# A change to a kernel

A Trainium2 kernel in raw Bass. Each change is traced through the code before it is run; then its result is given, and at the end why.

## The inputs

From the reference program:

~~~python
kernel_name = 'mk_gnn_resnorm_d1_gnn_r32_35d9a3'
~~~

The reference program's inputs, by name, type and shape:

~~~text
x: float32 [3125, 128]
src: int32 [53125]
dst: int32 [53125]
edge_attr_64: float32 [53125, 64]
L0_gnn_W1: float32 [320, 128]
L0_gnn_b1: float32 [128]
L0_gnn_W2: float32 [128, 128]
L0_gnn_b2: float32 [128]
L0_gnn_Wg: float32 [256, 128]
L0_gnn_bg: float32 [128]
L0_gnn_Wt: float32 [256, 128]
L0_gnn_bt: float32 [128]
L0_gnn_gamma: float32 [128]
L0_gnn_beta: float32 [128]
~~~

## The kernel

This version passes the check below. Parts that the changes do not touch are left out, as marked.

~~~python
from contextlib import ExitStack
import numpy as np
import concourse.bass as bass
from concourse import mybir
ALU = mybir.AluOpType
ACT = mybir.ActivationFunctionType
AX = mybir.AxisListType
F32 = mybir.dt.float32
I32 = mybir.dt.int32
F32R = mybir.dt.float32r
BF16 = mybir.dt.bfloat16
U16 = mybir.dt.uint16
P = 128
D = 128
DE = 64
WIN = 64
EPS = 1e-5
NG = 4
GT = 4
TILES = NG * GT
LAG = 2
CLOSE = 3
# ... lines 23 to 29 stand in the diff
    blocks = -(-n_nodes // P)
    iters = -(-n_edges // (TILES * P))
    assert iters - LAG == blocks - 1 and iters >= 6
    return blocks, iters * TILES, iters
def gnn_kernel(nc, x, xT, src_pt, dst_pt, dst_flat, base_tab, open_tab, efT,
               W1, b1, W2T, b2, Wg, bg, Wt, bt, gamma, beta, out):
    N = out.shape[0]
    NP = x.shape[0]
    NB, NT, ITERS = shapes(N, dst_pt.shape[1] * P)
    FINAL = ITERS - 1
# ... lines 40 to 43 left out
    LAST = NB - 1
    LAST_S = 1
    NS = 2
    OWN = 3
    NQ = len(PICKED)
    PC = GT - 1
    HALF = NB // 2
    with ExitStack() as ctx:
        def sb(name, shape, dt=F32):
            return ctx.enter_context(nc.sbuf_tensor(name, shape, dt))
        def ps(name, shape):
            return ctx.enter_context(nc.psum_tensor(name, shape, F32))
        def sem(name):
            return ctx.enter_context(nc.semaphore(name))
# ... lines 58 to 61 left out
        x_all = sb("x_all", [P, NB, D])
# ... lines 63 to 75 left out
        beta_bc = sb("beta_bc", [P, D])
# ... lines 77 to 124 left out
        xb = [sb(f"xb{s}", [P, D]) for s in range(NS)]
        scaled = [sb(f"scaled{s}", [P, D]) for s in range(NS)]
        ysum = [sb(f"ysum{s}", [P, D]) for s in range(NS)]
        stats = [sb(f"stats{s}", [P, 6]) for s in range(NS)]
        mvs = sb("mvs", [P, 2, 2])
        nhv = sb("nhv", [P, 2])
        yi = sb("yi", [P, 2], I32)
        ysq = sb("ysq", [P, 2])
        yst = sb("yst", [P, 2])
        rstd = sb("rstd", [P, 2])
        mv_one = sb("mv_one", [P, 2])
        nhv_one = sb("nhv_one", [P, 1])
# ... lines 137 to 142 stand in the diff
        sef = sb("sef", [DE, P])
        sgath = sb("sgath", [P, 2, D])
        sh = sb("sh", [P, D])
        shift = sb("shift", [P, 1])
        soh = sb("soh", [P, P])
        pre = [ps(f"pre{j}", [P, GT * D]) for j in range(NG)]
        pagg = [ps(f"pagg{r}", [P, 512]) for r in range(SUMS)]
        pnx = ps("pnx", [P, 512])
        pna = ps("pna", [P, 512])
        pflag = pagg[1]
# ... lines 153 to 200 left out
        cnt_half = sem("cnt_half")
        cnt_kept = sem("cnt_kept")
        vec_split = sem("vec_split")
        bias_in = sem("bias_in")
        cnt_ready = sem("cnt_ready")
        oh_ready = sem("oh_ready")
        pre_done = sem("pre_done")
        sum_done = sem("sum_done")
        h_ready = sem("h_ready")
# ... lines 210 to 215 stand in the diff
        node_x_mm = sem("node_x_mm")
        node_mm = sem("node_mm")
        xg_ready = sem("xg_ready")
        gt_ready = sem("gt_ready")
        th_ready = sem("th_ready")
        upd_ready = sem("upd_ready")
        chain = [sem(f"chain{s}") for s in range(NS)]
        cblk_ready = sem("cblk_ready")
        out_ready = sem("out_ready")
# ... lines 225 to 231 left out
        g_sum = sem("g_sum")
        g_h = sem("g_h")
        g_shift = sem("g_shift")
        g_oh = sem("g_oh")
        g_mm = sem("g_mm")
        g_added = sem("g_added")
        block = ctx.enter_context(nc.Block())
        def first(b):
            return isinstance(b, int) and b == 0
# ... lines 241 to 246 stand in the diff
            up, jj = divmod(j + d, NG)
            ii = i + up if up else i
            if isinstance(ii, int) and not 0 <= ii < ITERS:
                return None
            return ii, jj
        def out_buffer(b):
            return oblk_end[b - (LAST + 1 - OWN)] if isinstance(b, int) and b > LAST - OWN else oblk
        def closed(i, back=0):
            b = i - (LAG + back)
            return None if isinstance(b, int) and b < 0 else b
        def run_iterations(eng, body, between={}):
            for i in range(LAG + 3):
# ... lines 259 to 269 stand in the diff
            if j not in PICKED:
                return i * (16 * GT) + 16 * GT
            if isinstance(i, int):
                return 16 * sum(gathers(k, j) for k in range(i + 1))
            return i * (16 * PC) + 16 * (OPENING * GT - (OPENING - 1) * PC)
        def load_edges(eng, i, j):
            e0 = (i * TILES + j * GT) * P
            eng.dma_start(dstb[DE:P, j, :],
                          dst_flat[0:1, bass.ds(e0, GT * P)].to_broadcast([WIN, GT * P])).then_inc(edges_in[j], 16)
            eng.dma_start(lhs[0:DE, j, :], efT[:, bass.ds(e0, GT * P)]).then_inc(edges_in[j], 16)
        def load_base(eng, i, j):
            return eng.value_load(base_i[0:1, bass.ds(i * NG + j, 1)], min_val=0, max_val=N)
        def out_store(eng, b):
            eng.wait_ge(out_ready, b + 1)
            if isinstance(b, int) and b == LAST:
                eng.dma_start(out[b * P:N, :], out_buffer(b)[0:ROWS_LAST, :]).then_inc(out_done, 16)
            else:
                eng.dma_start(out[bass.ds(b * P, P), :], out_buffer(b)[:, :]).then_inc(out_done, 16)
        def loop_blocks(eng, stage):
            stage(0)
            with eng.Fori(1, NB - 1) as b:
# ... lines 291 to 293 left out
        def _(sp):
# ... lines 295 to 310 left out
            def load_sources(i, j):
                q = PICKED.index(j)
                if not (isinstance(i, int) and i == OPENING):
                    take_waits(sp)
                    sp.wait_ge(pick_ready[q], i - OPENING)
                sp.dma_start(srcb[q][:, :],
                             src16_d[bass.ds(i, 1), q * P:(q + 1) * P].to_broadcast([P, P])).then_inc(srcb_in[q], 16)
            def block_load(b, s=0):
                if not first(b) and s == 0:
                    sp.wait_ge(node_x_mm, b)
                sent = blk_in[s]
                sp.dma_start(xT_blk[s][:, :], xT[:, bass.ds(b * P, P)]).then_inc(sent, 16)
                sp.dma_start(x_all[:, bass.ds(b, 1), :].rearrange("p a f -> p (a f)"),
                             x[bass.ds(b * P, P), :]).then_inc(sent, 16)
            def body(i):
                for j in range(NG):
                    if not first(i):
                        sp.wait_ge(pre_done, i * NG + (j - NG + 1))
                    if is_picked(i, j + 1):
                        load_sources(i, j + 1)
                    base = load_base(sp, i, j)
                    if not first(i):
                        load_edges(sp, i, j)
                    if first(i) and j == 0:
                        sp.wait_ge(pdst_out, 16 * len(STORES))
                    sp.dma_start(win[DE:P, j, :], pdst_d[bass.ds(base, WIN), :]).then_inc(window_in[j], 16)
                    if j == 1 and closed(i, 1) is not None:
                        block_load(closed(i, 1))
# ... lines 339 to 342 left out
            with sp.If(bad_v == 0):
                run_iterations(sp, body)
                block_load(LAST - 1)
                block_load(LAST, LAST_S)
                for b in range(LAST - 3, LAST + 1):
                    out_store(sp, b)
            with sp.Else():
                def load_tile(t):
                    if not isinstance(t, int):
                        sp.wait_ge(g_pre, t)
                    sp.dma_start(sef[:, :], efT[:, bass.ds(t * P, P)]).then_inc(g_ef, 16)
                load_tile(0)
                with sp.Fori(1, NT) as t:
# ... lines 356 to 359 left out
        def _(pool):
# ... lines 361 to 363 left out
            for j in range(NG):
                for c in range(GT):
                    nc.gpsimd.indirect_dma_start(
                        out=gath[:, j, c, :], out_offset=None, in_=x,
                        in_offset=bass.IndirectOffsetOnAxis(ap=src_i[:, j * GT + c:j * GT + c + 1], axis=0)
# ... lines 369 to 371 left out
            def body(i):
                if first(i):
                    return
                for j in range(NG):
                    if isinstance(i, int) and i == 1:
                        pool.wait_ge(idx_ready, 1)
                        pool.wait_ge(turn_done, j + 1)
                    else:
                        pool.wait_ge(idx_ready, i * NG + (j + 2 - 2 * NG))
                        pool.wait_ge(sum_done, i * NG + (j + 1 - 2 * NG))
                        take_waits(pool)
                    for c in range(gathers(i, j)):
                        nc.gpsimd.indirect_dma_start(
# ... lines 385 to 392 stand in the diff
                    pool.wait_ge(g_idx, t + 1)
                    if not isinstance(t, int):
                        pool.wait_ge(g_sum, t)
                        take_waits(pool)
                    for c, table in enumerate((psrc_d, pdst_d)):
                        nc.gpsimd.indirect_dma_start(
                            out=sgath[:, c, :], out_offset=None, in_=table,
                            in_offset=bass.IndirectOffsetOnAxis(ap=sidx[:, c:c + 1], axis=0)).then_inc(g_gath, 16)
                gather_tile(0)
                with pool.Fori(1, NT) as t:
                    gather_tile(t)
        @block.scalar
        def _(act):
# ... lines 406 to 419 left out
            def load_weights():
# ... lines 421 to 426 left out
                act.dma_start(beta_bc[:, :], beta.to_broadcast([P, D])).then_inc(bc_in, 16)
# ... lines 428 to 443 left out
            def stage_copy(b, s, m):
                if not first(m):
                    act.wait_ge(node_mm, b)
                nc.scalar.activation(ablk[s][:, :], aggcnt[:, 0, bass.ds(b * P, P)], ACT.Copy).then_inc(ablk_ready, 1)
# ... lines 448 to 452 left out
            def stage_tanh(b, s, m):
                act.wait_ge(gt_ready, b + 1)
                if not first(m):
                    act.wait_ge(upd_ready, b)
                nc.scalar.activation(th[s][:, :], gt[s][:, :], ACT.Tanh).then_inc(th_ready, 1)
            def onehot_T(i, j):
                act.wait_ge(edges_in[j], i * 32 + 32)
                nc.scalar.activation(lhs[DE:P, j, :], dstb[DE:P, j, :], ACT.Abs,
                                     bias=base_col[DE:P, bass.ds(i * NG + j, 1)]).then_inc(away_ready, 1)
# ... lines 462 to 464 left out
            def next_idx(i, j):
                act.wait_ge(gath_in[j], gathered(i, j))
                nc.scalar.activation(idx[:, j, :], src_i[:, bass.ds(i * TILES + (TILES + j * GT), GT)],
# ... lines 468 to 477 left out
                nc.scalar.activation(cnt_use[DE:P, j, 0:1], cnt_win[DE:P, j:j + 1], ACT.Copy).then_inc(cnt_half, 1)
                act.wait_ge(cnt_half, i * NG + (j + 1))
                nc.scalar.activation(cnt_use[DE:P, j, 1:2], cnt_use[DE:P, j, 0:1], ACT.Identity,
                                     bias=cnt_win[DE:P, j:j + 1], scale=-1.0).then_inc(cnt_kept, 1)
            def body(i):
                for j in range(NG):
                    if not (isinstance(i, int) and (i in (0, FINAL) or i == 1 and j == 0)):
                        next_idx(i, j)
                    if isinstance(i, int) and i == FINAL and j == CLOSE:
# ... lines 487 to 492 stand in the diff
                    if j == CLOSE and closed(i) is not None:
                        act.wait_ge(added, i * NG + CLOSE)
                        stage_copy(*in_turn(closed(i)))
                    if first(i) and j == NG - 1:
                        next_idx(1, 0)
                    if near(i, j, 3) and not first(near(i, j, 3)[0]):
                        onehot_T(*near(i, j, 3))
                    if j == 3 and closed(i) is not None:
                        stage_xg(*in_turn(closed(i)))
                    if j == 0 and closed(i, 1) is not None:
                        stage_tanh(*in_turn(closed(i, 1)))
                    if j == 1 and closed(i, 3) is not None:
                        out_store(act, closed(i, 3))
                    if isinstance(i, int) and i == 2 and j == 1:
                        place_bias()
            with act.If(bad_v == 0):
                act.wait_ge(psrc_sb, NCH)
                nc.scalar.activation(parts[:, 0, :, :], pst[:, 0, :, :], ACT.Copy).then_inc(part_ready[0], 1)
                for j in range(NG):
                    onehot_T(0, j)
                load_weights()
# ... lines 514 to 520 stand in the diff
                stage_tanh(*ENDING)
            with act.Else():
                load_weights()
                halve()
                keep_fold()
                place_bias()
                def idx_tile(t):
                    if not isinstance(t, int):
                        act.wait_ge(g_gath, 32 * t)
                    nc.scalar.activation(sidx[:, 0:1], src_i[:, bass.ds(t, 1)], ACT.Copy).then_inc(g_idx_half, 1)
                    nc.scalar.activation(sidx[:, 1:2], dst_i[:, bass.ds(t, 1)], ACT.Copy).then_inc(g_idx, 1)
                    act.wait_ge(g_sum, t + 1)
                    if not isinstance(t, int):
# ... lines 534 to 536 left out
                with act.Fori(1, NT) as t:
                    idx_tile(t)
                act.wait_ge(g_added, NT * NB)
                def stage(b):
                    stage_copy(*in_turn(b))
                    stage_xg(*in_turn(b))
                    stage_tanh(*in_turn(b))
# ... lines 544 to 546 left out
        def _(pe):
# ... lines 548 to 578 left out
            def node_x(b, s, m):
                pe.wait_ge(blk_in[s], m * 32 + 32)
# ... lines 581 to 583 left out
            def node_bias(b, s, m):
                if isinstance(b, int):
# ... lines 586 to 590 left out
            def node_agg(b, s, m):
                if isinstance(b, int):
                    pe.wait_ge(fold_ready, 2)
                pe.wait_ge(ablk_ready, b + 1)
                if not first(m):
                    pe.wait_ge(gt_ready, b)
                nc.tensor.matmul(pa[s][:, 0:2 * D], lhsT=ablk[s][:, :], rhs=w2a[:, :],
                                 start=True, stop=True).then_inc(node_mm, 1)
            def pre_products(i, j):
# ... lines 600 to 606 left out
                if is_picked(i, j):
                    if isinstance(i, int) and i == OPENING:
                        for k in range(PIECES):
                            pe.wait_ge(part_ready[k], 1)
                    pe.wait_ge(pick_ready[PICKED.index(j)], i - (OPENING - 1))
# ... lines 612 to 614 left out
            def picked_rows(j, lo, hi):
                for b in range(lo, hi):
                    for k in range(PIECES):
                        mm = nc.tensor.matmul(pre[j][:, PC * D:(PC + 1) * D], lhsT=pick[PICKED.index(j)][:, b, :],
# ... lines 619 to 655 left out
            def body(i):
                for j in range(NG):
                    if near(i, j, -1):
                        agg_products(*near(i, j, -1))
                    if j == 0 and closed(i, 1) is not None:
                        node_agg(*in_turn(closed(i, 1)))
                    if near(i, j, 1) and is_picked(*near(i, j, 1)):
                        picked_rows((j + 1) % NG, HALF, NB).then_inc(pre_done, 1)
                    if near(i, j, 2) and not first(near(i, j, 2)[0]):
                        pre_products(*near(i, j, 2))
                    if j == 3 and closed(i) is not None:
                        node_x(*in_turn(closed(i)))
                        node_bias(*in_turn(closed(i)))
            with pe.If(bad_v == 0):
                pe.wait_ge(prep, PREP)
                for j in range(NG):
                    turn_rows(j)
                    if j == 1:
                        pe.wait_ge(pdst_sb, NCH)
                    if j > 0:
                        first_rows(j - 1)
                first_rows(NG - 1)
                for j in range(NG):
                    first_products(j)
                run_iterations(pe, body, {1: fold})
# ... lines 681 to 688 stand in the diff
                def sum_tile(t):
                    pe.wait_ge(g_ef, t * 16 + 16)
                    if not isinstance(t, int):
                        pe.wait_ge(g_sum, t)
                    nc.tensor.matmul(pre[0][:, 0:D], lhsT=sef[:, :], rhs=win[0:DE, 0, :],
                                     start=True, stop=True).then_inc(g_pre, 1)
                    pe.wait_ge(g_h, t + 1)
                    take_waits(pe)
                    with pe.Fori(0, NB) as b:
                        pe.wait_ge(g_oh, t * NB + b + 1)
# ... lines 699 to 702 left out
                with pe.Fori(1, NT) as t:
                    sum_tile(t)
                def stage(b):
                    node_x(*in_turn(b))
                    node_bias(*in_turn(b))
                    node_agg(*in_turn(b))
                loop_blocks(pe, stage)
        @block.vector
        def _(dve):
            def done(n):
# ... lines 713 to 718 stand in the diff
            nc.vector.tensor_copy(node_f[:, :], node_i[:, :]).then_inc(prep, 1)
            done(3)
            nc.vector.tensor_scalar(node_p[:, :], node_f[:, :], -1.0, float(WIN), ALU.mult, ALU.add).then_inc(prep, 1)
            nc.vector.tensor_scalar(ident[:, :], iota_f[:, :], node_f[:, 0:1], float(WIN), ALU.add,
                                    ALU.is_equal).then_inc(prep, 1)
            dve.wait_ge(src_in, 16)
            for q in range(NQ):
                nc.vector.tensor_copy(src_f[:, q, :], src_i[:, :].rearrange("p (i t) -> p i t", t=TILES)
                                      [:, :, PICKED[q] * GT + PC]).then_inc(srcf_ready, 1)
            done(4)
            nc.vector.tensor_scalar(node_ids[:, :, :], iota_f[:, 0:NB].rearrange("p (b a) -> p b a", a=1)
                                    .to_broadcast([P, NB, P]), float(P), node_p[:, 0:1], ALU.mult,
                                    ALU.add).then_inc(prep, 1)
# ... lines 732 to 745 left out
            nc.vector.tensor_scalar(base_col[:, :], base_f[:, :], -1.0, node_f[:, 0:1], ALU.mult,
                                    ALU.add).then_inc(prep, 1)
# ... lines 748 to 760 left out
            nc.vector.tensor_reduce(bad[:, 3:4], bad[:, 0:3], AX.X, ALU.add).then_inc(bad_ready, 1)
            for n in range(2 * NCH):
# ... lines 763 to 765 left out
                    nc.vector.tensor_copy(src16[:, :], pflag[0:ITERS, P:(1 + NQ) * P]).then_inc(src16_ready, 1)
                    dve.wait_ge(b1_in, 16)
                lo, hi = n % NCH * XCH, min((n % NCH + 1) * XCH, NB)
                bk = banks[n % len(banks)][:, 0:(hi - lo) * D].rearrange("p (b f) -> p b f", f=D)
                dve.wait_ge(tab_mm, n + 1)
                if n < NCH:
                    nc.vector.tensor_copy(pst[:, 0, lo:hi, :], bk).then_inc(psrc_sb, 1)
                else:
                    b1v = b1_bc[:, :].rearrange("p (a f) -> p a f", a=1).to_broadcast([P, hi - lo, D])
# ... lines 775 to 787 stand in the diff
            def count_rows(b, s, m):
                if not first(m):
                    dve.wait_ge(node_x_mm, b)
                blk = bass.ds(b * P, P)
                nc.vector.tensor_scalar(cblk[s][HI:LO + 1, :], aggcnt[HI:LO + 1, 1, blk], 1.0, None,
                                        ALU.max).then_inc(cnt_ready, 1)
                nc.vector.tensor_scalar(cblk[s][SOME:SOME + PIECES, :], aggcnt[SOME:SOME + PIECES, 1, blk], 0.0, None,
                                        ALU.is_gt).then_inc(cnt_ready, 1)
                dve.wait_ge(cnt_ready, b * 2 + 2)
# ... lines 797 to 807 left out
                dve.wait_ge(vec_split, 3)
                nc.vector.tensor_tensor(vec_parts[:, 2, :], vec_rest[:, :], vec_parts[:, 1, :],
                                        ALU.subtract).then_inc(vec_split, 1)
            def gate_sum(b, s, m, per=CHAIN):
                dve.wait_ge(xg_ready, b + 1)
                nc.vector.reciprocal(rcp[s][:, :], px[s][:, 2 * D:2 * D + 1]).then_inc(chain[s], 1)
                after(s, m, 1, per)
                dve.wait_ge(node_mm, b + 1)
                if not first(m):
# ... lines 817 to 831 stand in the diff
                nc.vector.scalar_tensor_tensor(out=upd[s][:, :], in0=mix[s][:, :], scalar=0.5,
                                               in1=th[s][:, D:2 * D], op0=ALU.mult, op1=ALU.add).then_inc(upd_ready, 1)
                dve.wait_ge(upd_ready, b + 1)
                nc.vector.bn_stats(stats[s][:, :], upd[s][:, :]).then_inc(chain[s], 1)
                after(s, m, AT_MOM1 + 1, per)
                if not isinstance(b, int):
                    take_waits(dve)
                nc.vector.bn_aggr(mvs[:, 0, :], stats[s][:, :]).then_inc(chain[s], 1)
            def rsqrt_pair(s, m, per=CHAIN):
                after(s, m, AT_RSTD, per)
                nc.vector.tensor_scalar(nhv[:, :], mvs[:, :, 1], EPS, -0.5, ALU.add, ALU.mult).then_inc(chain[s], 1)
                after(s, m, AT_RSTD + 1, per)
                nc.vector.tensor_scalar(yi[:, :], nhv[:, :].bitcast(I32), -0.5, MAGIC,
                                        ALU.mult, ALU.add).then_inc(chain[s], 1)
                for step in range(NEWTON):
                    y = rstd[:, :] if step else yi[:, :].bitcast(F32)
                    after(s, m, AT_RSTD + 2 + 3 * step, per)
                    nc.vector.tensor_tensor(ysq[:, :], y, y, ALU.mult).then_inc(chain[s], 1)
                    after(s, m, AT_RSTD + 3 + 3 * step, per)
                    nc.vector.tensor_tensor(yst[:, :], ysq[:, :], nhv[:, :], ALU.mult).then_inc(chain[s], 1)
# ... lines 852 to 868 stand in the diff
            def norm_out(b, s, mv, y):
                if out_buffer(b) is oblk and not first(b):
                    dve.wait_ge(out_done, b * 16)
                nc.vector.tensor_scalar(out_buffer(b)[:, :], ysum[s][:, :], mv, y, ALU.subtract,
                                        ALU.mult).then_inc(out_ready, 1)
            def norm_one(b, s, m, per):
                after(s, m, CHAIN, per)
                nc.vector.tensor_scalar(nhv_one[:, :], mv_one[:, 1:2], EPS, -0.5, ALU.add, ALU.mult).then_inc(chain[s], 1)
                after(s, m, CHAIN + 1, per)
                nc.vector.tensor_scalar(yi_one[:, :], nhv_one[:, :].bitcast(I32), -0.5, MAGIC,
                                        ALU.mult, ALU.add).then_inc(chain[s], 1)
                for step in range(NEWTON):
                    y = rstd_one[:, :] if step else yi_one[:, :].bitcast(F32)
                    after(s, m, CHAIN + 2 + 2 * step, per)
                    nc.vector.scalar_tensor_tensor(out=yst_one[:, :], in0=y, scalar=y, in1=nhv_one[:, :],
                                                   op0=ALU.mult, op1=ALU.mult).then_inc(chain[s], 1)
                    after(s, m, CHAIN + 3 + 2 * step, per)
                    nc.vector.scalar_tensor_tensor(out=rstd_one[:, :], in0=yst_one[:, :], scalar=1.5, in1=y,
                                                   op0=ALU.add, op1=ALU.mult).then_inc(chain[s], 1)
                after(s, m, CHAIN_ONE, per)
                norm_out(b, s, mv_one[:, 0:1], rstd_one[:, :])
            def prepare(i, j):
# ... lines 891 to 893 left out
                r0 = (rel[:, bass.ds(i * TILES + j * GT, GT)].rearrange("p (k a) -> p k a", a=1)
                      .to_broadcast([P, GT, WIN]))
                nc.vector.tensor_tensor(onehot[:, j, :, :], i0, r0, ALU.is_equal).then_inc(oh_ready, 1)
            def add_rows(i, j):
# ... lines 898 to 900 left out
                nc.vector.tensor_tensor(z, z, gath[:, j, 0:gathers(i, j), :], ALU.add).then_inc(sum_done, 1)
            def pick_sources(i, j):
                q = PICKED.index(j)
                dve.wait_ge(srcb_in[q], i * 16 - 16 * (OPENING - 1))
# ... lines 905 to 910 left out
            def add_window(i, j, base):
                dve.wait_ge(agg_done, i * NG + (j + 1))
                if not (first(i) and j == 0):
                    dve.wait_ge(added, i * NG + j)
                w = aggcnt[:, :, bass.ds(base, WIN)]
                nc.vector.tensor_tensor(w, w, pagg[j % SUMS][:, 0:2 * WIN]
                                        .rearrange("p (a w) -> p a w", w=WIN), ALU.add).then_inc(added, 1)
            def norm_pair(b):
                rsqrt_pair(0, b)
# ... lines 920 to 925 stand in the diff
                    if isinstance(i, int) and i == FINAL and j == CLOSE:
                        return
                    if not first(i):
                        add_rows(i, j)
                    back = near(i, j, -1)
                    if back:
                        base = load_base(dve, *back)
                    if near(i, j, 1):
                        prepare(*near(i, j, 1))
                    if back:
                        add_window(*back, base)
                    if first(i) and j == 0:
                        dve.wait_ge(part_ready[1], 1)
                        nc.vector.tensor_tensor(parts[:, 2, :, :], rest, parts[:, 1, :, :],
                                                ALU.subtract).then_inc(part_ready[2], 1)
                    if j == CLOSE and closed(i) is not None:
                        dve.wait_ge(added, i * NG + CLOSE)
                        count_rows(*in_turn(closed(i)))
                    if near(i, j, NG) and is_picked(*near(i, j, NG)):
                        pick_sources(*near(i, j, NG))
                    if j == 0 and closed(i, 1) is not None:
                        gate_sum(*in_turn(closed(i, 1)))
                    if j == 1 and closed(i, 1) is not None:
                        mix_in(*in_turn(closed(i, 1)))
                    if j == 2 and closed(i, 1) is not None:
                        norm_pair(closed(i, 1))
                    if j == 3 and closed(i, 1) is not None:
                        moments_out(*in_turn(closed(i, 1)), mvs[:, 1, :])
            def close_last():
                add_window(FINAL, CLOSE - 1, load_base(dve, FINAL, CLOSE - 1))
# ... lines 956 to 982 stand in the diff
                    dve.wait_ge(turn_done, j + 1)
                    nc.vector.tensor_copy(h[:, j, :, :], turned[j % len(turned)][:, :]
                                          .rearrange("p (c f) -> p c f", f=D)).then_inc(rowsT_ready, 1)
                    if j == 1:
                        dve.wait_ge(part_ready[0], 1)
                        dve.wait_ge(tab_mm, 2 * NCH)
                        nc.vector.tensor_tensor(rest, pst[:, 0, :, :], parts[:, 0, :, :],
                                                ALU.subtract).then_inc(rest_ready, 1)
                dve.wait_ge(zero_ready, 2)
                run_iterations(dve, body, {2: split_bias})
                close_last()
            with dve.Else():
                def sum_tile(t):
                    dve.wait_ge(g_pre, t + 1)
                    dve.wait_ge(g_gath, t * 32 + 32)
                    if not isinstance(t, int):
                        dve.wait_ge(g_h, t)
                    nc.vector.tensor_tensor(pre[1][:, 0:D], pre[0][:, 0:D], sgath[:, 0, :], ALU.add).then_inc(g_sum0, 1)
                    dve.wait_ge(g_sum0, t + 1)
                    nc.vector.tensor_tensor(pre[1][:, 0:D], pre[1][:, 0:D], sgath[:, 1, :], ALU.add).then_inc(g_sum, 1)
                    if not isinstance(t, int):
                        dve.wait_ge(g_oh, t * NB)
                    nc.vector.tensor_copy(shift[:, :], dst_f[:, bass.ds(t, 1)]).then_inc(g_shift, 1)
                    with dve.Fori(0, NB) as b:
                        dve.wait_ge(g_shift, t * (NB + 1) + b + 1)
                        nc.vector.tensor_scalar(soh[:, :], iota_f[:, :], shift[:, 0:1], None,
                                                ALU.is_equal).then_inc(g_oh, 1)
                        dve.wait_ge(g_oh, t * NB + b + 1)
                        nc.vector.tensor_scalar(shift[:, :], shift[:, :], float(P), None,
                                                ALU.subtract).then_inc(g_shift, 1)
                        dve.wait_ge(g_mm, t * NB + b + 1)
                        w = aggcnt[:, 0:2, bass.ds(b * P, P)]
                        nc.vector.tensor_tensor(w, w, pagg[0][:, 0:2 * P].rearrange("p (a w) -> p a w", a=2),
                                                ALU.add).then_inc(g_added, 1)
                    dve.wait_ge(g_added, t * NB + NB)
                dve.wait_ge(zero_ready, 2)
                split_bias()
                sum_tile(0)
                with dve.Fori(1, NT) as t:
                    sum_tile(t)
                def stage(b):
                    count_rows(*in_turn(b))
# ... lines 1025 to 1030 stand in the diff
                loop_blocks(dve, stage)
def kernel(x, src, dst, edge_attr_64, L0_gnn_W1, L0_gnn_b1, L0_gnn_W2, L0_gnn_b2, L0_gnn_Wg, L0_gnn_bg,
           L0_gnn_Wt, L0_gnn_bt, L0_gnn_gamma, L0_gnn_beta):
    import concourse.bacc as _bacc
    from concourse.bass_utils import run_bass_kernel_spmd as _run
    x, src, dst, ef = (np.asarray(a) for a in (x, src, dst, edge_attr_64))
    n, e = x.shape[0], src.shape[0]
    nb, nt, iters = shapes(n, e)
    src_p = np.concatenate([src, np.zeros(nt * P - e, src.dtype)])
    dst_p = np.concatenate([dst, np.full(nt * P - e, n, dst.dtype)])
    x_p = np.concatenate([x, np.zeros((nb * P - n, D), x.dtype)])
    ef_p = np.concatenate([ef, np.zeros((nt * P - e, DE), ef.dtype)])
    opened = np.array([[P * max(i - LAG + (j >= CLOSE), 0) for j in range(NG)] for i in range(iters)], np.int32)
# ... lines 1044 to 1059 left out
~~~

## The check

Each version is built for the chip and then run in the instruction-level simulator with its race detector on. The run must end, and the outputs must be finite and agree with the reference within bounds. A version can fail by a data race, a semaphore race, a deadlock, NaN or inf, wrong values, a read of memory that it has not written, or a refusal by the build. The simulator fills memory that was never written with NaN and refuses most reads of bytes that still belong to an earlier tile.

## Change 1, to the kernel above

~~~diff
--- before.py
+++ after.py
@@ -23,7 +23,7 @@
 BR = 128
 HI, LO, SOME, EACH = 0, 32, 64, 96
 PICKED = (1, 3)
-OPENING = 2
+OPENING = 1
 PIECES = 3
 SPAN = 5
 def shapes(n_nodes, n_edges):
@@ -137,6 +137,11 @@
         yi_one = sb("yi_one", [P, 1], I32)
         yst_one = sb("yst_one", [P, 1])
         rstd_one = sb("rstd_one", [P, 1])
+        mv_out = sb("mv_out", [P, 2])
+        rstd_out = sb("rstd_out", [P, 1])
+        rstd_end = sb("rstd_end", [P, 1])
+        var_eps = [sb(f"var_eps{k}", [P, 2]) for k in range(4)]
+        power = sb("power", [P, 2])
         oblk = sb("oblk", [P, D])
         oblk_end = [sb(f"oblk_end{k}", [P, D]) for k in range(OWN)]
         sidx = sb("sidx", [P, 2], I32)
@@ -210,6 +215,8 @@
         zero_ready = sem("zero_ready")
         agg_done = sem("agg_done")
         added = sem("added")
+        root_ready = sem("root_ready")
+        power_ready = sem("power_ready")
         passed = sem("passed")
         blk_in = [sem(f"blk_in{s}") for s in range(NS)]
         ablk_ready = sem("ablk_ready")
@@ -241,6 +248,15 @@
         def in_turn(b):
             return (b, 0, b)
         ENDING = (LAST, LAST_S, 0)
+        NEWTON = 3
+        AT_MOM1 = 4
+        AT_RSTD = AT_MOM1 + 2
+        AT_APPLY = AT_RSTD + 2 + 3 * NEWTON
+        AT_MOM2 = AT_APPLY + 2
+        CHAIN = AT_MOM2 + 2
+        CHAIN_ONE = CHAIN + 2 + 2 * NEWTON
+        ROOT = 1 + 3 * NEWTON
+        CLOSING = (LAST - 1) * CHAIN
         def take_waits(eng):
             eng.sem_inc(passed, 1)
         def near(i, j, d):
@@ -259,11 +275,12 @@
                 if i in between:
                     between[i]()
                 body(i)
-            with eng.Fori(LAG + 3, FINAL) as i:
+            with eng.Fori(LAG + 3, FINAL - 1) as i:
                 body(i)
+            body(FINAL - 1)
             body(FINAL)
         def is_picked(i, j):
-            return j in PICKED and (not isinstance(i, int) or i >= OPENING)
+            return j in PICKED and (not isinstance(i, int) or i >= OPENING and i != FINAL)
         def gathers(i, j):
             return PC if is_picked(i, j) else GT
         def gathered(i, j):
@@ -385,8 +402,20 @@
                             out=gath[:, j, c, :], out_offset=None, in_=psrc_d,
                             in_offset=bass.IndirectOffsetOnAxis(ap=idx[:, j, c:c + 1], axis=0)).then_inc(gath_in[j], 16)
             pool.wait_ge(psrc_out, 16 * len(STORES))
+            def root(k, y):
+                n = 1 if k else 2
+                nc.gpsimd.tensor_tensor(y, var_eps[k][:, 0:n], power[:, 0:n], ALU.pow).then_inc(root_ready, 1)
             with pool.If(bad_v == 0):
                 run_iterations(pool, body)
+                pool.wait_ge(power_ready, 1)
+                pool.wait_ge(chain[0], CLOSING + AT_RSTD + 1)
+                root(0, rstd[:, :])
+                pool.wait_ge(chain[0], CLOSING + CHAIN - ROOT + 1)
+                root(1, rstd_out[:, :])
+                pool.wait_ge(chain[1], AT_RSTD + 1)
+                root(2, rstd_end[:, :])
+                pool.wait_ge(chain[1], CHAIN - ROOT + 1)
+                root(3, rstd_one[:, :])
             with pool.Else():
                 pool.wait_ge(pdst_out, 16 * len(STORES))
                 def gather_tile(t):
@@ -487,6 +516,7 @@
                         act.wait_ge(added, i * NG + CLOSE)
                         stage_copy(*in_turn(closed(i)))
                         stage_xg(*in_turn(closed(i)))
+                        stage_tanh(*in_turn(LAST - 1))
                         silu(i, j)
                         break
                     silu(i, j)
@@ -514,7 +544,6 @@
                 act.wait_ge(rest_ready, 1)
                 nc.scalar.activation(parts[:, 1, :, :], rest, ACT.Copy).then_inc(part_ready[1], 1)
                 run_iterations(act, body, {1: halve, 2: keep_fold})
-                stage_tanh(*in_turn(LAST - 1))
                 act.wait_ge(added, ITERS * NG)
                 stage_copy(*ENDING)
                 stage_xg(*ENDING)
@@ -681,8 +710,8 @@
                 node_x(*ENDING)
                 node_agg(*in_turn(LAST - 1))
                 agg_products(FINAL, NG - 1)
+                node_agg(*ENDING)
                 node_bias(*ENDING)
-                node_agg(*ENDING)
             with pe.Else():
                 pe.wait_ge(pdst_sb, NCH)
                 fold()
@@ -713,6 +742,7 @@
                 dve.wait_ge(prep, n)
             nc.vector.memset(ones[:, :], 1.0).then_inc(ones_ready, 1)
             nc.vector.memset(mvs[:, :, :], 1.0).then_inc(prep, 1)
+            nc.vector.memset(power[:, :], -0.5).then_inc(power_ready, 1)
             nc.vector.memset(aggcnt[:, 1, :], 0.0).then_inc(zero_ready, 1)
             dve.wait_ge(iota_ready, 2)
             nc.vector.tensor_copy(iota_f[:, :], iota_i[:, :]).then_inc(prep, 1)
@@ -775,13 +805,6 @@
                     nc.vector.tensor_tensor(pst[:, 1, lo:hi, :], bk, b1v, ALU.add).then_inc(pdst_sb, 1)
             dve.wait_ge(flag_ready, 1)
             bad_v = dve.value_load(flag[0:1, 0:1], min_val=0, max_val=3 * P)
-            NEWTON = 3
-            AT_MOM1 = 4
-            AT_RSTD = AT_MOM1 + 2
-            AT_APPLY = AT_RSTD + 2 + 3 * NEWTON
-            AT_MOM2 = AT_APPLY + 2
-            CHAIN = AT_MOM2 + 2
-            CHAIN_ONE = CHAIN + 2 + 2 * NEWTON
             MAGIC = float(0x5F3759DF - 0x40400000)
             def after(s, m, n, per):
                 dve.wait_ge(chain[s], m * per + n)
@@ -817,15 +840,20 @@
                     dve.wait_ge(th_ready, b)
                 nc.vector.scalar_tensor_tensor(out=gt[s][:, :], in0=pa[s][:, 0:2 * D], scalar=rcp[s][:, :],
                                                in1=xg[s][:, :], op0=ALU.mult, op1=ALU.add).then_inc(gt_ready, 1)
-            def mix_in(b, s, m, per=CHAIN):
-                dve.wait_ge(th_ready, b + 1)
+            def shift_x(b, s, m):
                 dve.wait_ge(blk_in[s], m * 32 + 32)
                 if isinstance(b, int):
                     dve.wait_ge(bc_in, 32)
+                nc.vector.tensor_tensor(xb[s][:, :], x_all[:, bass.ds(b, 1), :].rearrange("p a f -> p (a f)"),
+                                        beta_bc[:, :], ALU.add).then_inc(chain[s], 1)
+            def mix_in(b, s, m, per=CHAIN, shift=True):
+                dve.wait_ge(th_ready, b + 1)
+                dve.wait_ge(blk_in[s], m * 32 + 32)
                 xv = x_all[:, bass.ds(b, 1), :].rearrange("p a f -> p (a f)")
                 nc.vector.tensor_tensor(diff[s][:, :], xv, th[s][:, D:2 * D], ALU.subtract).then_inc(chain[s], 1)
-                nc.vector.tensor_tensor(xb[s][:, :], xv, beta_bc[:, :], ALU.add).then_inc(chain[s], 1)
-                after(s, m, 2, per)
+                if shift:
+                    shift_x(b, s, m)
+                after(s, m, 2 if shift else 3, per)
                 nc.vector.scalar_tensor_tensor(out=mix[s][:, :], in0=th[s][:, 0:D], scalar=1.0, in1=diff[s][:, :],
                                                op0=ALU.add, op1=ALU.mult).then_inc(chain[s], 1)
                 after(s, m, AT_MOM1, per)
@@ -852,17 +880,21 @@
                     after(s, m, AT_RSTD + 4 + 3 * step, per)
                     nc.vector.scalar_tensor_tensor(out=rstd[:, :], in0=yst[:, :], scalar=1.5, in1=y,
                                                    op0=ALU.add, op1=ALU.mult).then_inc(chain[s], 1)
-            def norm_in(b, s, m, per=CHAIN):
-                after(s, m, AT_APPLY, per)
+            def add_eps(k, var, s, n):
+                after(s, 0, n, CHAIN)
+                nc.vector.tensor_scalar(var_eps[k][:, 0:(1 if k else 2)], var, EPS, None, ALU.add).then_inc(chain[s], 1)
+            def scale_in(b, s, m, per=CHAIN, less=0):
+                after(s, m, AT_APPLY - less, per)
                 nc.vector.scalar_tensor_tensor(out=scaled[s][:, :], in0=upd[s][:, :], scalar=mvs[:, 0, 0:1],
                                                in1=gamma_bc[:, :], op0=ALU.subtract, op1=ALU.mult).then_inc(chain[s], 1)
-                after(s, m, AT_APPLY + 1, per)
-                nc.vector.scalar_tensor_tensor(out=ysum[s][:, :], in0=scaled[s][:, :], scalar=rstd[:, 0:1],
+            def norm_in(b, s, m, per=CHAIN, less=0, y=rstd[:, 0:1]):
+                after(s, m, AT_APPLY + 1 - less, per)
+                nc.vector.scalar_tensor_tensor(out=ysum[s][:, :], in0=scaled[s][:, :], scalar=y,
                                                in1=xb[s][:, :], op0=ALU.mult, op1=ALU.add).then_inc(chain[s], 1)
-            def moments_out(b, s, m, mv, per=CHAIN):
-                after(s, m, AT_MOM2, per)
+            def moments_out(b, s, m, mv, per=CHAIN, less=0):
+                after(s, m, AT_MOM2 - less, per)
                 nc.vector.bn_stats(stats[s][:, :], ysum[s][:, :]).then_inc(chain[s], 1)
-                after(s, m, AT_MOM2 + 1, per)
+                after(s, m, AT_MOM2 + 1 - less, per)
                 if not isinstance(b, int):
                     take_waits(dve)
                 nc.vector.bn_aggr(mv, stats[s][:, :]).then_inc(chain[s], 1)
@@ -920,6 +952,7 @@
                 if not first(b):
                     after(0, b, AT_APPLY, CHAIN)
                     norm_out(b - 1, 0, mvs[:, 1, 0:1], rstd[:, 1:2])
+                scale_in(b, 0, b)
                 norm_in(b, 0, b)
             def body(i):
                 for j in range(NG):
@@ -956,27 +989,34 @@
                 dve.wait_ge(added, FINAL * NG + CLOSE)
                 count_rows(*in_turn(LAST - 1))
                 moments_out(*in_turn(LAST - 2), mvs[:, 1, :])
+                gate_sum(*in_turn(LAST - 1))
                 add_rows(FINAL, NG - 1)
                 base = load_base(dve, FINAL, NG - 1)
-                gate_sum(*in_turn(LAST - 1))
                 mix_in(*in_turn(LAST - 1))
+                add_eps(0, mvs[:, :, 1], 0, CLOSING + AT_RSTD)
+                scale_in(*in_turn(LAST - 1), less=ROOT)
                 add_window(FINAL, NG - 1, base)
                 dve.wait_ge(added, ITERS * NG)
                 count_rows(*ENDING)
-                rsqrt_pair(0, LAST - 1)
+                dve.wait_ge(root_ready, 1)
+                norm_out(LAST - 2, 0, mvs[:, 1, 0:1], rstd[:, 1:2])
+                dve.wait_ge(out_ready, LAST - 1)
+                norm_in(*in_turn(LAST - 1), less=ROOT)
+                moments_out(*in_turn(LAST - 1), mv_out[:, :], less=ROOT)
+                add_eps(1, mv_out[:, 1:2], 0, CLOSING + CHAIN - ROOT)
                 gate_sum(*ENDING)
-                after(0, LAST - 1, AT_APPLY, CHAIN)
-                norm_out(LAST - 2, 0, mvs[:, 1, 0:1], rstd[:, 1:2])
-                norm_in(*in_turn(LAST - 1))
-                moments_out(*in_turn(LAST - 1), mvs[:, 1, :])
-                mix_in(*ENDING)
-                after(0, LAST - 1, CHAIN, CHAIN)
-                rsqrt_pair(LAST_S, 0)
-                norm_in(*ENDING)
-                after(LAST_S, 0, AT_APPLY, CHAIN)
-                norm_out(LAST - 1, 0, mvs[:, 1, 0:1], rstd[:, 1:2])
-                moments_out(*ENDING, mv_one[:, :])
-                norm_one(*ENDING, CHAIN_ONE)
+                shift_x(*ENDING)
+                mix_in(*ENDING, shift=False)
+                add_eps(2, mvs[:, 0, 1:2], LAST_S, AT_RSTD)
+                scale_in(*ENDING, less=ROOT)
+                dve.wait_ge(root_ready, 2)
+                norm_out(LAST - 1, 0, mv_out[:, 0:1], rstd_out[:, :])
+                dve.wait_ge(root_ready, 3)
+                norm_in(*ENDING, less=ROOT, y=rstd_end[:, :])
+                moments_out(*ENDING, mv_one[:, :], less=ROOT)
+                add_eps(3, mv_one[:, 1:2], LAST_S, CHAIN - ROOT)
+                dve.wait_ge(root_ready, 4)
+                norm_out(LAST, LAST_S, mv_one[:, 0:1], rstd_one[:, :])
             with dve.If(bad_v == 0):
                 prepare(0, 0)
                 for j in range(NG):
@@ -1025,6 +1065,7 @@
                     gate_sum(*in_turn(b), CHAIN_ONE)
                     mix_in(*in_turn(b), CHAIN_ONE)
                     rsqrt_pair(0, b, CHAIN_ONE)
+                    scale_in(*in_turn(b), CHAIN_ONE)
                     norm_in(*in_turn(b), CHAIN_ONE)
                     moments_out(*in_turn(b), mv_one[:, :], CHAIN_ONE)
                     norm_one(*in_turn(b), CHAIN_ONE)
~~~

### Trace

**1. Hunks, in order.**
- `OPENING` 2→1: picked tiles (j=1,3) start at iteration 1.
- New SBUF: `mv_out`, `rstd_out`, `rstd_end`, `var_eps[0..3]`, `power`, a few dozen bytes per partition.
- New semaphores `root_ready`, `power_ready`.
- Chain constants move outward; `ROOT`, `CLOSING` are added.
- `run_iterations` peels `FINAL-1`; `is_picked` excludes `FINAL`.
- Pool gets four `root` calls with `ALU.pow`.
- ACT: `stage_tanh(LAST-1)` moves before `silu(FINAL, 3)`.
- PE: `node_agg(*ENDING)` goes before `node_bias(*ENDING)`.
- DVE: memset of `power`; `shift_x`, `add_eps`, `scale_in` are split out; `close_last` is reordered; the fallback stage gains `scale_in`.

**2. Gather counts with OPENING=1.** Pool issues 4 per slot at i=0, 3 at i=1 for j=1, and 4 at FINAL. `gathered(1,1)` is 16*(4+3)=112, matching 64+48. In the loop the formula gives i*48+16*(1*4-0)=i*48+64; at i=5 that is 304 = 64+5*48. FINAL uses the integer sum, whose last term is 4, so the peeled formula agrees. Column 3 of `gath[:, 1]` is refilled at FINAL; the Pool wait on `sum_done` covers `add_rows(FINAL-1, 1)`, which follows all earlier readers. `next_idx` writes all GT indices. Closed.

**3. Why FINAL-1 is peeled.** A symbolic i in `near(i, j, 4)` gives i+1, which `is_picked` treats as picked. The last symbolic i is FINAL-2, giving FINAL-1, truly picked. From FINAL-1, `near` returns integer FINAL, not picked: no `pick_sources`, no `picked_rows`, no `load_sources`. All engines share the predicate. The omitted lines of `pre_products` decide where `pre_done` is raised for an unpicked tile; the printed calls match.

**4. Does the earlier opening deadlock?** DVE (0,1) runs `pick_sources(1,1)`, waiting `srcb_in[0]` ≥ 16*1-0=16. SP sends it at (1,0), after `pdst_out` and `pre_done` ≥ 4+(0-4+1)=1. The `first_products` calls precede PE's body. DVE's `h` copies come before its own body, so they do not depend on this pick. Before the pick DVE does `add_window(0,0)`, which needs `agg_done` 1 from PE (0,1), before any picked work there. DVE (0,3) needs SP (1,2), hence `pre_done` 3, within the four first products. PE (0,3) `pre_products(1,1)` waits for `pick_ready[0]` ≥ 1 (DVE (0,1)) and `part_ready[2]` (DVE (0,0)). No cycle.

**5. Waits of the sources.** `load_sources(1, …)` skips the reuse wait only for i=OPENING, the first use. For i=2 it waits `pick_ready` ≥ 1. PE waits `i-(OPENING-1)`=1 at i=1. Whether the `src16_d` store has landed is decided in omitted SP lines; the load was wait-free at its first use before too, and nothing printed between (1,0) and (2,0) waits on that store, so the shift removes no visible wait for it. Reuse of `pick`: DVE (1,1) runs `add_rows(1,1)` before `pick_sources(2,1)`. The exact wait inside it stands in omitted lines. What `rest` names is also omitted, so any alias with `pick` cannot be tested.

**6. Peeled integer indices.** FINAL=LAST+1. At FINAL-1, `norm_pair(LAST-3)` outputs block LAST-4; at FINAL, block LAST-3. Neither exceeds LAST-OWN, so both use `oblk`. Block LAST-3 waits `out_done` ≥ 16*(LAST-3), met by ACT stores 0..LAST-4, the last at (FINAL,1). `take_waits` is skipped for integer blocks, but the value waits remain. Closed.

**7. ACT's moved tanh.** Could `stage_tanh(LAST-1)` before `silu(FINAL,3)` lock? It waits `gt_ready` ≥ LAST, from `gate_sum(LAST-1)`. That now stands before `add_rows(FINAL, NG-1)`, needing `xg_ready` (ACT just before) and `node_mm` ≥ LAST. PE issues `node_x(*ENDING)` and `node_agg(*in_turn(LAST-1))` before `agg_products(FINAL, NG-1)`, the consumer of that silu. `node_bias(LAST-1)` needs `count_rows(LAST-1)`, earlier on DVE. `upd_ready` ≥ LAST-1 comes from DVE (FINAL,1). DVE then supplies `add_rows`, and silu follows. No cycle.

**8. PE swap.** `node_agg(*ENDING)` waits `ablk_ready` ≥ LAST+1 from `stage_copy(*ENDING)`, which needs only `added`; m=0 skips the other waits. Could its `start=True` spoil the open sum from `node_x`? `px` is read to column 256 (257 columns) and `pa` takes 256; 513 fp32 exceed a 512-value bank, so they lie in different banks. The Trainium skill's PSUM page confines the clearing to the output's own bank. Closed.

**9. chain[0] for LAST-1.** AT_RSTD=6, AT_APPLY=17, AT_MOM2=19, CHAIN=21, ROOT=10. Blocks 0..LAST-2 give CLOSING=21*(LAST-1). Then reciprocal 1, diff 2, xb 3, mix 4, stats 5, aggr 6, `add_eps(0)` 7. Pool waits +7. `scale_in` waits 17-10=7 and makes 8; `norm_in` waits 8, makes 9; moments wait 9 and 10, make 11; `add_eps(1)` makes 12. Pool waits 21-10+1=12. All match.

**10. chain[1] for ENDING.** Reciprocal 1, `shift_x` 2, diff 3. With `shift=False` the mix waits 3, so `diff` has landed; a wait of 2 would not have covered it. Mix 4, stats 5, aggr 6, eps 7, scale 8, norm 9, moments 11, eps 12. Pool's waits are 7 and 12. `shift_x` itself waits `blk_in[1]` 32 and `bc_in` 32. Closed.

**11. Reuse in close_last.** `scale_in(LAST-1)` now precedes `norm_out(LAST-2)`, so its completion no longer shows that the latter has read `ysum[0]`. `norm_in` overwrites `ysum[0]`. The line `dve.wait_ge(out_ready, LAST - 1)` stands between them, and block LAST-2's output is increment LAST-1. This closes it. `norm_out(LAST-1)` reads `ysum[0]`, `mv_out`, `rstd_out`, none rewritten later. The ENDING `bn_aggr` rewrites `mvs[:, 0]`, last read by `scale_in(LAST-1)`, finished before `norm_in` by the wait of 8.

**12. Cross-engine roots.** Pool writes `rstd` after +7. Earlier DVE readers (`norm_in(LAST-2)`, `norm_out(LAST-3)`) stand ahead on a queue that the skill's PSUM page calls strict FIFO; moreover the chain waits inside `moments_out(LAST-2)` follow them. DVE reads `rstd` only after `root_ready` 1, `rstd_out` after 2, `rstd_end` after 3, `rstd_one` after 4. Each `var_eps[k]` is written once. `power` is filled by memset and awaited by `power_ready`. `mvs[:, :, 1]` has both columns written: slot 1 by `moments_out(LAST-2)`, slot 0 by this block.

**13. Legality and value of pow.** The operands are SBUF fp32, [P,2] or [P,1], equal shapes, no PSUM, so the skill's ban on GpSimd PSUM access is not met. It does not say whether GpSimd takes `ALU.pow` in a two-tensor form. The base is variance+EPS>0 and the exponent -0.5, giving the same reciprocal root as Newton's steps. No finite-value fault follows.

**14. Fallback.** `scale_in` then `norm_in`, both with CHAIN_ONE, make the same two increments as the old `norm_in`; `mix_in` with `shift=True` keeps diff, xb and a wait of 2. The counts stay 29 per block.

**15. Weighing.** No printed line produces a fault. Remaining risks are the builder's view of pow on Pool and omitted aliases touched by the earlier pick. The riskiest new access is the `ysum[0]` overwrite by `norm_in(LAST-1)`, closed by `dve.wait_ge(out_ready, LAST - 1)`. The forecast is a pass.

Verdict before the run: it passes the check (chance of passing: 77 in 100).

### Result

The version passed the check. It also gave the right result on a Trainium2 chip.

## Why change 1 passed

A near version failed with a data race:

~~~text
RaceCondition: Single-core race (core 0)
WRITE(ysum0) without proper synchronization with prior op READ(ysum0) which is DVE instruction #1241, but this WRITE is only synchronized with DVE instructions through #1239.
[cut]
~~~

From that version to this one:

~~~diff
--- before.py
+++ after.py
@@ -1001,4 +1001,5 @@
                 dve.wait_ge(root_ready, 1)
                 norm_out(LAST - 2, 0, mvs[:, 1, 0:1], rstd[:, 1:2])
+                dve.wait_ge(out_ready, LAST - 1)
                 norm_in(*in_turn(LAST - 1), less=ROOT)
                 moments_out(*in_turn(LAST - 1), mv_out[:, :], less=ROOT)
~~~

Block LAST-2's output `norm_out(LAST - 2, 0, ...)` reads `ysum[0]`, and `norm_in(*in_turn(LAST - 1), less=ROOT)` overwrites it. In the passing kernel the scaling was the first half of `norm_in`, issued after that read. The second half's wait for AT_APPLY + 1 therefore named a later DVE instruction than the read.

The change issues `scale_in(*in_turn(LAST - 1), less=ROOT)` before the read, so `norm_in`'s chain wait, CLOSING + 17 + 1 - 10 = CLOSING + 8, only shows that the scaling ended. `root_ready` 1 comes from Pool and does not depend on the read either. `dve.wait_ge(out_ready, LAST - 1)` repairs this: `norm_out(b)` makes `out_ready` b + 1, so block LAST-2 makes it LAST-1.

The near version differs by that line alone. Its message names `WRITE(ysum0)` against DVE read #1241, with synchronization only through #1239; the read is likely `norm_out(LAST - 2)` and the write likely `norm_in(LAST - 1)`. The deciding rule, that a DVE write over an earlier DVE read needs synchronization covering that read, comes from the message. The PSUM page's strict FIFO for VectorE's queue did not satisfy the checker. Whether the near version would corrupt data on a chip is not run. The passing version ran correctly there.

The trace in hindsight. The forecast was right. Step 11 decided it: it found that the early `scale_in` no longer covers the read of `ysum[0]` and closed this with the `out_ready` wait. The chain counts of steps 9 and 10 (7, 8, 9, 11, 12) recount correctly, as do 304 in step 2 and 29 in step 14.

Step 8 is false in "m=0 skips the other waits": with an integer block `node_agg` still executes `pe.wait_ge(fold_ready, 2)`. Only the `gt_ready` wait is skipped, and nothing deadlocks.

The result settles step 13's doubt: the build accepts the two-tensor `ALU.pow` on Pool and its values suffice. It also shows that the omitted lines of steps 3 and 5 (`pre_products`, the `src16_d` store, `rest`) produced no failure in these runs. Step 4 rested partly on the unseen `first_products`, and step 8 on the unseen placement of `px` and `pa`.

To carry over. When one half of a DVE pair is moved ahead of a read of a buffer that the other half overwrites, check that the overwrite still waits on a semaphore count that the read itself, or a later compute instruction on that engine, raises, or stands behind an explicit drain.
